# Batched lattice, convolution and gate mix, then a quantised residual convolution

A Trainium2 kernel in Tile, and a series of changes to it. Each change is traced through the code, then its result is given.

The kernel normalises 32 images into DRAM scratch and works in groups of `GB` = 4: `lattice` runs 15 logistic map steps per channel while `nca`, `gate` and the next group's `normalise` are interleaved as generators by `together` and `both`. PE runs the matmuls in code order in that phase, and the other engines' work is ordered by Tile through tile dependencies and slot reuse. `gate` mixes the two branches, stores rows to `y_s` and gathers statistics per image. The last phase loads each `y_s[b]` as 19 blocks of 16 rows by 8 channels, quantises it into `qt`, convolves with `qw` in PSUM, adds `y` back and stores the result. Rows outside the image are zeroed in scratch from `borders`, and masks remove them where zero in `y` is not zero after normalisation.

## The inputs

The reference program's inputs, by name, type and shape:

~~~text
x: float32 [32, 8, 256, 256]
L0_conv_K_local: float32 [8, 1, 3, 3]
L0_conv_Wp: float32 [128, 8, 3, 3]
L0_conv_bp: float32 [128]
L0_conv_Wu: float32 [8, 128, 1, 1]
L0_conv_bu: float32 [8]
L0_conv_Wg1: float32 [8, 24, 3, 3]
L0_conv_bg1: float32 [8]
L0_conv_Wg2: float32 [8, 8, 1, 1]
L0_conv_bg2: float32 [8]
L1_conv_weight: float32 [8, 8, 3, 3]
L1_conv_bias: float32 [8]
~~~

## The kernel

This version passes the check below.

~~~python
from contextlib import ExitStack
import numpy as np
import concourse.bass as bass
import concourse.tile as tile
from concourse import mybir
from concourse._compat import with_exitstack
F32 = mybir.dt.float32
BF16 = mybir.dt.bfloat16
F32R = mybir.dt.float32r
AF = mybir.ActivationFunctionType
ALU = mybir.AluOpType
AX = mybir.AxisListType
DRAM = bass.MemoryType.DRAM
PSUM = bass.MemoryType.PSUM
P = 128
C = 8
H = W = 256
HID = 128
R_CML, EPS_CML, BETA, STEPS = 3.9, 0.3, 0.15, 15
GN_EPS = 1e-5
MAX_Q = 127.0
ROUND = 1.5 * 2.0**23
NB = 19
STEP = 14
PW = W + 2
PROWS = 268
ROW = 2 * C * PW
R4 = 32
NT = 9
TSTEP = 28
NJ = W // 4
GB = 4
NBUF = 3 * GB
FLOOR = -1.0e12
K_M, K_A, K_B, K_MASK, K_JUNK, K_GRP = 0, 384, 512, 640, 644, 646
K_COLS = 650
def _constants():
    r, c = np.arange(P) // C, np.arange(P) % C
    k = np.zeros((P, K_COLS), np.float32)
    for dy in range(3):
        k[:, K_M + dy * P : K_M + (dy + 1) * P] = r[:, None] - r[None, :] == dy - 1
    n = 2 * H * W
    same = (c[:, None] // 2) == (c[None, :] // 2)
    mask_a = (r >= 1) & (r <= 14)
    mask_b = (r >= 1) & (r <= 4)
    k[:, K_A : K_A + P] = same * mask_a[:, None] * (18.0 * W / n)
    k[:, K_B : K_B + P] = same * mask_b[:, None] * (1.0 * W / n)
    k[:, K_MASK + 0] = mask_a
    k[:, K_MASK + 1] = mask_b
    k[:, K_MASK + 2] = r >= 1
    k[:, K_MASK + 3] = r <= 4
    q = np.arange(P) // R4
    k[:, K_JUNK + 0] = q >= 1
    k[:, K_JUNK + 1] = q == 0
    for g in range(4):
        k[:, K_GRP + g] = c // 2 == g
    return k
def _patches(kl):
    q, r = np.arange(P) // R4, 2 * (np.arange(P) % 16) + np.arange(P) // 16 % 2
    dq, ky = q[:, None] - q[None, :], r[:, None] - r[None, :] + 1
    upper = (q >= 2)[:, None] & np.ones((P, P), bool)
    kxs = [dq + 2, dq, np.where(upper, dq - 2, dq + 4)]
    out, centre = np.zeros((P, kl.shape[0], 3, P), np.float32), np.zeros((P, 3, P), np.float32)
    for i, kx in enumerate(kxs):
        ok = (kx >= 0) & (kx <= 2) & (ky >= 0) & (ky <= 2)
        for c in range(kl.shape[0]):
            out[:, c, i, :] = np.where(ok, kl[c][ky.clip(0, 2), kx.clip(0, 2)], 0.0)
        centre[:, i, :] = (kx == 1) & (ky == 1)
    return out, centre
@with_exitstack
def kernel_body(
    ctx: ExitStack,
    tc: tile.TileContext,
    x: bass.AP,
    konst: bass.AP,
    kloc: bass.AP,
    kcen: bass.AP,
    wp: bass.AP,
    wu: bass.AP,
    wg1: bass.AP,
    wg2: bass.AP,
    w1: bass.AP,
    bp: bass.AP,
    bvec: bass.AP,
    out: bass.AP,
):
    nc = tc.nc
    B = x.shape[0]
    V, S, G, T = nc.vector, nc.scalar, nc.gpsimd, nc.tensor
    def dram_ap(t, offset, dims):
        return bass.AP(t.tensor, t.offset + offset, dims)
    cp = ctx.enter_context(tc.tile_pool(name="const", bufs=1))
    dp = ctx.enter_context(tc.tile_pool(name="scratch", bufs=1, space=DRAM))
    masks = cp.tile([P, 4], F32, name="masks")
    sel_a = cp.tile([P, P], F32, name="sel_a")
    sel_b = cp.tile([P, P], F32, name="sel_b")
    avg = cp.tile([P, P], F32, name="avg")
    mhalf = cp.tile([P, 4], F32, name="mhalf")
    lw = cp.tile([P, C, 3, P], F32, name="lw")
    junk = cp.tile([P, 2], F32, name="junk")
    grp = cp.tile([P, 4], F32, name="grp")
    mean_x = cp.tile([P, B, 4], F32, name="mean_x")
    rstd_x = cp.tile([P, B, 4], F32, name="rstd_x")
    gw = cp.tile([P, 9, P], F32, name="gw")
    gw2 = cp.tile([P, P], F32, name="gw2")
    qw = cp.tile([P, 3, P], BF16, name="qw")
    wp_hi = cp.tile([P, 3, HID], F32R, name="wp_hi")
    wp_lo = cp.tile([P, 3, HID], F32R, name="wp_lo")
    wu_z = cp.tile([HID, 56], F32, name="wu_z")
    bp_sb = cp.tile([P, 1], F32, name="bp_sb")
    bv = cp.tile([P, 4], F32, name="bv")
    sw = cp.tile([P, 1], F32, name="sw")
    mean_y = cp.tile([P, B], F32, name="mean_y")
    rstd_y = cp.tile([P, B], F32, name="rstd_y")
    dev_y = cp.tile([P, B], F32, name="dev_y")
    zt = cp.tile([P, 64], F32, name="zt")
    xp_s = [dp.tile([PROWS, 2, C, PW], F32, name=f"xp_s{i}") for i in range(NBUF)]
    xq_s = [dp.tile([C, H, 4, NJ], F32, name=f"xq_s{i}") for i in range(NBUF)]
    cm_s = [dp.tile([PROWS, C, W], F32, name=f"cm_s{i}") for i in range(NBUF)]
    nc_s = [dp.tile([PROWS, C, W], F32, name=f"nc_s{i}") for i in range(NBUF)]
    y_s = [dp.tile([PROWS, C, W], F32, name=f"y_s{b}") for b in range(B)]
    with tc.tile_pool(name="prep", bufs=1) as pp, tc.tile_pool(name="prep2", bufs=2) as pp2:
        kt = pp.tile([P, K_COLS], F32, name="kt")
        nc.sync.dma_start(kt, konst)
        nc.sync.dma_start(lw, kloc)
        kc = pp.tile([P, 3, P], F32, name="kc")
        nc.sync.dma_start(kc, kcen)
        g1 = pp.tile([P, 216], F32, name="g1")
        nc.sync.dma_start(g1, wg1)
        g2 = pp.tile([P, C], F32, name="g2")
        nc.sync.dma_start(g2, wg2)
        wl = pp.tile([P, 72], F32, name="wl")
        nc.sync.dma_start(wl, w1)
        wp32 = pp.tile([P, 3, HID], F32, name="wp32")
        nc.sync.dma_start(wp32, wp)
        V.tensor_copy(wp_hi, wp32)
        V.tensor_tensor(wp_lo, wp32, wp_hi.bitcast(F32), ALU.subtract)
        G.memset(wu_z, 0.0)
        nc.sync.dma_start(wu_z[:, 24:32], wu)
        nc.sync.dma_start(bp_sb, bp)
        nc.sync.dma_start(bv, bvec)
        G.memset(zt, 0.0)
        borders = []
        for t, n, w in (
            *((t, 2 * C, PW) for t in xp_s),
            *((t, C, W) for t in (*nc_s[:GB], *cm_s[:GB], *nc_s[GB:], *cm_s[GB:], *y_s)),
        ):
            k = 64 if w == W else 43
            for row, m in ((0, 1), (257, 5), (262, 5), (267, 1)):
                borders.append(
                    (
                        dram_ap(t, row * n * w, [[w, m * n], [k, w // k], [1, k]]),
                        zt[: m * n, :k].unsqueeze(1).to_broadcast([m * n, w // k, k]),
                    )
                )
        for _ in range(4 * GB):
            nc.scalar.dma_start(*borders.pop(0))
        V.tensor_copy(masks, kt[:, K_MASK : K_MASK + 4])
        V.tensor_copy(junk, kt[:, K_JUNK : K_JUNK + 2])
        V.tensor_copy(grp, kt[:, K_GRP : K_GRP + 4])
        V.tensor_copy(sel_a, kt[:, K_A : K_A + P])
        V.tensor_copy(sel_b, kt[:, K_B : K_B + P])
        G.memset(avg, 1.0 / P)
        G.memset(mhalf, -0.5)
        lin = -R_CML * (1.0 - BETA)
        V.tensor_scalar(kc, kc, lin * (1.0 - EPS_CML), None, ALU.mult)
        for c in range(C):
            V.scalar_tensor_tensor(lw[:, c], lw[:, c], lin * EPS_CML, kc, ALU.mult, ALU.add)
        def blocks(dst, src, off):
            for dy in range(3):
                t = kt[:, K_M + dy * P : K_M + (dy + 1) * P].rearrange("p (r o) -> p r o", o=C)
                w = src[:, off(dy) : off(dy) + C].unsqueeze(1).to_broadcast([P, 16, C])
                if dy == 0:
                    V.tensor_tensor(dst.rearrange("p (r o) -> p r o", o=C), t, w, ALU.mult)
                else:
                    tmp = pp2.tile([P, P], F32, name="tmp", tag="tmp")
                    V.tensor_tensor(tmp.rearrange("p (r o) -> p r o", o=C), t, w, ALU.mult)
                    V.tensor_tensor(dst, dst, tmp, ALU.add)
        for s in range(3):
            for dx in range(3):
                blocks(gw[:, s * 3 + dx, :], g1, lambda dy: ((s * 3 + dy) * 3 + dx) * C)
        V.tensor_tensor(
            gw2.rearrange("p (r o) -> p r o", o=C),
            kt[:, K_M + P : K_M + 2 * P].rearrange("p (r o) -> p r o", o=C),
            g2.unsqueeze(1).to_broadcast([P, 16, C]),
            ALU.mult,
        )
        wmax = pp.tile([P, 1], F32, name="wmax")
        V.tensor_reduce(wmax, wl, AX.X, ALU.max, apply_absolute_value=True)
        wall = pp.tile([P, 1], F32, name="wall")
        G.partition_all_reduce(wall, wmax, P, bass.bass_isa.ReduceOp.max)
        V.reciprocal(sw, wall)
        V.tensor_scalar(sw, sw, MAX_Q, None, ALU.mult)
        V.tensor_scalar(wl, wl, sw, None, ALU.mult)
        V.tensor_scalar(wl, wl, ROUND, ROUND, ALU.add, ALU.subtract)
        V.tensor_scalar(wl, wl, MAX_Q, -MAX_Q, ALU.min, ALU.max)
        for dx in range(3):
            t32 = pp2.tile([P, P], F32, name="t32", tag="t32")
            blocks(t32, wl, lambda dy: (dy * 3 + dx) * C)
            V.tensor_copy(qw[:, dx, :], t32)
    with ExitStack() as one:
        one.enter_context(tc.manual_schedule(engines={mybir.EngineType.PE}))
        pool = lambda name, bufs, **kw: one.enter_context(
            tc.tile_pool(name=name, bufs=bufs, reuse_waits="tile", **kw)
        )
        hp, xp, sp2, gp, bp2 = pool("hp", 12), pool("xp", 4), pool("sp2", 1), pool("gp", 3), pool("bp2", 2)
        st, imp, wk, wk1, np_ = pool("st", 2), pool("imp", 3), pool("wk", 2), pool("wk1", 2), pool("np", 1)
        ps_c, ps_a = pool("ps_c", 6, space=PSUM), pool("ps_a", 2, space=PSUM)
        fixed = lambda shape, name, dt=F32: np_.tile(shape, dt, name=name)
        hi, lo = fixed([P, 2, 2, PW], "hi", F32R), fixed([P, 2, 2, PW], "lo", F32R)
        xnbs = [fixed([P, 2, PW], f"xnb{i}") for i in range(2)]
        cmbs = [fixed([P, 2, PW], f"cmb{i}") for i in range(3)]
        nbs = [fixed([P, 2, PW], f"nb{i}") for i in range(3)]
        for t in (hi, lo):
            for w in (0, PW - 1):
                G.memset(t[:, :, :, w].bitcast(F32), 0.0)
        for t in (*xnbs, *cmbs, *nbs):
            for w in (0, PW - 1):
                G.memset(t[:, :, w], 0.0)
        TU = 2 * NT
        m_a = [fixed([P, TU, NJ + 2], f"m_a{i}") for i in range(2)]
        m_b = [fixed([P, TU, NJ + 1], f"m_b{i}") for i in range(2)]
        d_a = [fixed([P, TU, NJ], f"d_a{i}") for i in range(4)]
        d_b = [fixed([P, TU, NJ + 1], f"d_b{i}") for i in range(4)]
        for t in m_a:
            G.memset(t[:, :, 0], 0.0)
            G.memset(t[:, :, NJ + 1], 0.0)
        for t in d_b:
            G.memset(t[:, :, 0], 0.0)
            G.memset(t[:, :, NJ], 0.0)
        def normalise(jobs):
            def begin(b, gs):
                xrs = []
                for g in gs:
                    xr = xp.tile([P, 2, 2, W], F32, name="xr", tag="xr")
                    nc.sync.dma_start(
                        xr.rearrange("p c h w -> p (c h) w"),
                        dram_ap(x, (b * C + 2 * g) * H * W, [[W, P], [P * W, 4], [1, W]]),
                    )
                    xrs.append(xr)
                return b, gs, xrs
            def take(b, gs, xrs):
                mv = st.tile([P, 2, 2], F32, name="mv", tag="mv")
                stats = st.tile([P, 2, 2, 6], F32, name="stats", tag="stats")
                for i, xr in enumerate(xrs):
                    for j in range(2):
                        V.bn_stats(stats[:, i, j, :], xr[:, j].rearrange("p h w -> p (h w)"))
                    V.bn_aggr(mv[:, i, :], stats[:, i].rearrange("p j s -> p (j s)"))
                return b, gs, xrs, mv
            def scale(b, gs, xrs, mv):
                n = len(gs)
                m = mean_x[:, b, gs[0] : gs[0] + n]
                pm = ps_c.tile([P, 512], F32, name="pm", tag="pt")
                T.matmul(pm[:, 0:n], avg, mv[:, :n, 0], start=True, stop=True)
                V.tensor_copy(m, pm[:, 0:n])
                e = st.tile([P, 2], F32, name="e", tag="e")[:, :n]
                V.tensor_tensor(e, mv[:, :n, 0], m, ALU.subtract)
                V.tensor_tensor(e, e, e, ALU.mult)
                V.tensor_tensor(e, e, mv[:, :n, 1], ALU.add)
                return e
            def stores(b, g, xq):
                for h in range(2):
                    nc.sync.dma_start(
                        dram_ap(xq_s[b % NBUF], (2 * g * H + P * h) * W, [[W, P], [H * W, 2], [1, W]]),
                        xq[:, :, h].rearrange("p c q j -> p c (q j)"),
                    )
                for h in range(2):
                    for j, src in enumerate((hi, lo)):
                        nc.sync.dma_start(
                            dram_ap(
                                xp_s[b % NBUF],
                                (1 + P * h) * ROW + (C * j + 2 * g) * PW,
                                [[ROW, P], [PW, 2], [1, PW]],
                            ),
                            src.bitcast(F32)[:, :, h, :],
                        )
                ready.add((b, g))
            def end(b, gs, xrs, e):
                n = len(gs)
                pv = ps_c.tile([P, 512], F32, name="pv", tag="pt")
                T.matmul(pv[:, 0:n], avg, e, start=True, stop=True)
                rstd = rstd_x[:, b, gs[0] : gs[0] + n]
                V.tensor_scalar(rstd, pv[:, 0:n], GN_EPS, None, ALU.add)
                G.tensor_tensor(rstd, rstd, mhalf[:, 0:n], ALU.pow)
                for g, xr in zip(gs, xrs):
                    flat = xr.rearrange("p c h w -> p (c h w)")
                    V.tensor_scalar(
                        flat, flat, mean_x[:, b, g : g + 1], rstd_x[:, b, g : g + 1],
                        ALU.subtract, ALU.mult,
                    )
                    xq = sp2.tile([P, 2, 2, 4, NJ], F32, name="xq", tag="xq")
                    S.activation(
                        xq.rearrange("p c h q j -> p (c h) q j"),
                        xr.rearrange("p c h (j q) -> p (c h) q j", q=4),
                        AF.Copy,
                    )
                    inner = lambda t: t[:, :, :, 1 : 1 + W]
                    V.tensor_copy(inner(hi), xr)
                    G.tensor_tensor(inner(lo), xr, inner(hi).bitcast(F32), ALU.subtract)
                    yield 0.5
                    stores(b, g, xq)
                    yield 0.5
            ahead = None
            for job in [*jobs, None]:
                now = begin(*job) if job else None
                yield 0.5
                if ahead:
                    e = scale(*ahead)
                    yield 1.0
                    yield from end(*ahead[:3], e)
                ahead = take(*now) if job else None
                yield 0.5
        NG = B // GB
        ready = set()
        def lattice(g):
            def load(u):
                c, out, dmas = u % C, [], []
                assert all((u // C * GB + i, c // 2) in ready for i in range(GB))
                for s in range(2):
                    i = (2 * u + s) % 4
                    da, db = d_a[i], d_b[i]
                    for k in range(2):
                        src = xq_s[((u // C) * GB + 2 * s + k) % NBUF]
                        ts = slice(NT * k, NT * k + NT)
                        for i in range(8):
                            q, odd = divmod(i, 2)
                            dims = [[2 * W, 16], [TSTEP * W, NT], [1, NJ]]
                            dmas.append(
                                (
                                    da[16 * i : 16 * i + 16, ts, :],
                                    dram_ap(src, (c * H + odd) * W + q * NJ, dims),
                                )
                            )
                    dmas.append((db[R4:, :, 0:NJ], da[: P - R4, :, :]))
                    dmas.append((db[:R4, :, 1 : 1 + NJ], da[P - R4 :, :, :]))
                    out.append((da, db))
                return out, dmas
            def begin(ds, ts):
                (da, _), (_, db) = ds
                V.scalar_tensor_tensor(
                    m_a[0][:, ts, 1 : 1 + NJ], da[:, ts, :], 1.0, da[:, ts, :], ALU.subtract, ALU.mult
                )
                V.scalar_tensor_tensor(m_b[1][:, ts, :], db[:, ts, :], 1.0, db[:, ts, :], ALU.subtract, ALU.mult)
                for t in (*ds[0], *ds[1]):
                    S.activation(t[:, ts, :], t[:, ts, :], AF.Copy, scale=BETA)
            def store(b, c, fmt, t, k):
                dmas = []
                for q in range(4):
                    o = 1 if fmt == "b" and q == 0 else 0
                    phase = (q if fmt == "a" else (q + 3) % 4) * NJ
                    for odd in range(2):
                        part = R4 * q + 16 * odd
                        dst = dram_ap(
                            cm_s[b % NBUF],
                            ((3 + odd) * C + c) * W + phase,
                            [[2 * C * W, 14], [TSTEP * C * W, NT], [1, NJ]],
                        )
                        dmas.append((dst, t[part + 1 : part + 15, NT * k : NT * k + NT, o : o + NJ]))
                qs = ((0, 4, 0, 0),) if fmt == "a" else ((0, 1, 3, 1), (1, 4, 0, 0))
                for i, row, tile_ in ((0, 0, 0), (15, H - 2, NT - 1)):
                    for q0, q1, phase, o in qs:
                        dst = dram_ap(
                            cm_s[b % NBUF],
                            ((1 + row) * C + c) * W + phase * NJ,
                            [[NJ, q1 - q0], [C * W, 2], [1, NJ]],
                        )
                        dmas.append(
                            (dst, t[R4 * q0 + i : R4 * q1 : 16, NT * k + tile_, o : o + NJ])
                        )
                return dmas
            def background(n):
                for _ in range(min(n, len(later))):
                    nc.sync.dma_start(*later.pop(0))
                    n -= 1
                    issued[0] += 1
                if g == 0 and units.keys() - {0}:
                    for _ in range(min(n, len(borders))):
                        nc.sync.dma_start(*borders.pop(0))
            def exchange(t, k):
                above, below = slice(NT * k, NT * k + NT - 1), slice(NT * k + 1, NT * k + NT)
                nc.sync.dma_start(t[0::16, below, :], t[14::16, above, :])
                nc.sync.dma_start(t[15::16, above, :], t[1::16, below, :])
            tiles = [slice(6 * i, 6 * i + 6) for i in range(3)]
            if g == 0:
                units[0], dmas = load(0)
                for d in dmas:
                    nc.sync.dma_start(*d)
                for ts in tiles:
                    begin(units[0], ts)
            for c in range(C):
                u = g * C + c
                ds = units[u]
                for step in range(STEPS):
                    if step == 7 and u + 1 < NG * C:
                        units[u + 1], dmas = load(u + 1)
                        later.extend(dmas)
                    if step == STEPS - 1:
                        background(len(later))
                    for i, ts in enumerate(tiles):
                        jobs = []
                        for s in range(2):
                            a2b = (step + s) % 2 == 0
                            n = NJ + 1 if a2b else NJ
                            pt = ps_c.tile([P, 512], F32, name="pt", tag="pt")
                            jobs.append((s, a2b, n, pt[:, : 6 * n].rearrange("p (t j) -> p t j", j=n)))
                        for part in range(3):
                            for s, a2b, n, pt in jobs:
                                own = m_a[s][:, ts, 1 : 2 + NJ] if a2b else m_b[s][:, ts, 0:NJ]
                                beside = m_a[s][:, ts, 0 : 1 + NJ] if a2b else m_b[s][:, ts, 1 : 1 + NJ]
                                low = a2b == (part != 1)
                                half = slice(0, 64) if low else slice(64, P)
                                k = 2 if part == 2 else 0 if a2b else 1
                                T.matmul(
                                    pt[half], lw[:, c, k, half], beside if part == 2 else own,
                                    start=part < 2, stop=part > 0,
                                )
                        for s, a2b, n, pt in jobs:
                            gt = gp.tile([P, 6 * (NJ + 1)], F32, name="gt", tag="gt")
                            gt = gt[:, : 6 * n].rearrange("p (t j) -> p t j", j=n)
                            d = ds[s][1 if a2b else 0]
                            V.scalar_tensor_tensor(gt, pt, FLOOR, d[:, ts, :], ALU.max, ALU.add)
                            if step == STEPS - 1:
                                V.tensor_scalar(d[:, ts, :], gt, 0.0001, 1.0 - 0.0001, ALU.max, ALU.min)
                                continue
                            to = m_b[s][:, ts, :] if a2b else m_a[s][:, ts, 1 : 1 + NJ]
                            V.scalar_tensor_tensor(to, gt, 1.0, gt, ALU.subtract, ALU.mult)
                            if a2b:
                                edge = m_b[s][:, ts, 0 : NJ + 1 : NJ]
                                G.tensor_tensor(
                                    edge, edge, junk.unsqueeze(1).to_broadcast([P, 6, 2]), ALU.mult
                                )
                        for s, a2b, n, pt in jobs:
                            for k in range(2):
                                if i != k + 1:
                                    continue
                                if step == STEPS - 1:
                                    b = g * GB + 2 * s + k
                                    later.extend(store(b, c, "b" if a2b else "a", ds[s][1 if a2b else 0], k))
                                elif not a2b:
                                    exchange(m_a[s], k)
                        if step == STEPS - 1 and u + 1 in units:
                            begin(units[u + 1], ts)
                        background(3)
                    yield 5.91
            stored[g] = issued[0] + len(later)
            if g == NG - 1:
                background(len(later))
        ROWS = ((2, 4, 10, 12, 3, 5, 11, 13), (1, 6, 8, 14, 7, 9))
        FIRST, LAST = (2, 4, 10, 12), (1, 7, 9, 14)
        RUNS = (
            (((2, 4, 0),), ((10, 4, 0),)),
            (((6, 2, 0), (1, 1, 2)), ((8, 2, 0), (14, 1, 2))),
        )
        def rows(b, p, part):
            im = imp.tile([P, 2, 4, PW], F32R, name="im", tag="im")
            if p == 9:
                for q in range(2):
                    nc.sync.dma_start(
                        im.bitcast(F32)[64 * q : 64 * q + 48, 0, :2, :],
                        dram_ap(xp_s[b % NBUF], (252 + 2 * q) * ROW, [[PW, 48], [ROW, 2], [1, PW]]),
                    )
                return im
            for q, runs in enumerate(RUNS[part]):
                for first, n, at in runs:
                    for k in range(2):
                        nc.sync.dma_start(
                            im.bitcast(F32)[64 * q : 64 * q + 48, k, at : at + n, :],
                            dram_ap(
                                xp_s[b % NBUF],
                                (28 * p + STEP * k + first - 1) * ROW,
                                [[PW, 48], [ROW, n], [1, PW]],
                            ),
                        )
            return im
        loaded = {}
        def nca(b):
            def hidden(pair):
                phs = [ps_c.tile([P, 512], F32, name="ph", tag="pt") for _ in pair]
                n = pair[0].shape[1] * W
                for dx in range(3):
                    for w in (wp_hi, wp_lo):
                        for i, (ph, rhs) in enumerate(zip(phs, pair)):
                            T.matmul(
                                ph[:, :n].rearrange("p (h w) -> p h w", w=W),
                                w[64 * i : 64 * i + 48, dx, :],
                                rhs[:, :, dx : dx + W],
                                start=(dx == 0 and w is wp_hi),
                                stop=(dx == 2 and w is wp_lo),
                            )
                hs = []
                for ph in phs:
                    h = hp.tile([P, 512], F32, name="h", tag="h")
                    S.activation(h[:, :n], ph[:, :n], AF.Relu, bias=bp_sb)
                    hs.append(h)
                return hs
            def place(acc, rr, h, cols, first, last):
                g, i = rr // 4, rr % 4
                T.matmul(
                    acc[32 * g : 32 * g + 32, :cols], wu_z[:, 24 - 8 * i : 56 - 8 * i], h,
                    start=first, stop=last,
                )
            def products(acc, part, hs):
                for rr in ROWS[part]:
                    place(acc, rr, hs[rr], 512, rr in FIRST, rr in LAST)
            pend = done = None
            def drain():
                acc, p, part, hs = pend
                products(acc, part, hs)
                if part == 1:
                    o = wk.tile([P, 2, W], F32, name="nca", tag="nca", bufs=3)
                    S.activation(
                        o, acc.rearrange("p (k w) -> p k w", w=W), AF.Sigmoid, bias=bv[:, 2:3]
                    )
                    return (
                        dram_ap(
                            nc_s[b % NBUF],
                            (2 * STEP * p + 1) * C * W,
                            [[W, STEP * C], [STEP * C * W, 2], [1, W]],
                        ),
                        o[C : 15 * C],
                    )
            ahead = loaded.pop(b, None) or rows(b, 0, 0)
            for p in range(9):
                for part in range(2):
                    im = ahead
                    ahead = rows(b, p + part, 1 - part)
                    hs = {}
                    for i in range(4 - part):
                        two = hidden([im[64 * q : 64 * q + 48, :, i, :] for q in range(2)])
                        for q, runs in enumerate(RUNS[part]):
                            first, n, at = runs[0] if i < runs[0][1] else runs[1]
                            hs[first + i - at] = two[q]
                        if i == 1 and pend:
                            if done:
                                nc.sync.dma_start(*done)
                            done = drain()
                            pend = None
                            yield 4.8
                        elif i == 1 or i == 3 - part:
                            yield 1.4 * (i % 2 + 1)
                    if part == 0:
                        acc = ps_a.tile([P, 512], F32, name="acc", tag="acc")
                    pend = (acc, p, part, hs)
            im = ahead
            if all((b + 1, g) in ready for g in range(4)):
                loaded[b + 1] = rows(b + 1, 0, 0)
            two = hidden([im[64 * q : 64 * q + 48, 0, :2, :] for q in range(2)])
            yield 1.4
            if done:
                nc.sync.dma_start(*done)
            nc.sync.dma_start(*drain())
            yield 2.0
            acc = ps_a.tile([P, 512], F32, name="acc", tag="acc")
            for rr in (1, 4, 2, 3):
                i = rr - 1
                place(acc, rr, two[i // 2][:, (i % 2) * W : (i % 2) * W + W], W, rr in (1, 4), rr in (3, 4))
            o = wk.tile([P, 2, W], F32, name="nca", tag="nca", bufs=3)
            S.activation(o[:40, 0, :], acc[:40, :W], AF.Sigmoid, bias=bv[:40, 2:3])
            nc.sync.dma_start(dram_ap(nc_s[b % NBUF], 253 * C * W, [[W, 4 * C], [1, W]]), o[C : 5 * C, 0, :])
            yield 0.5
        def scales(b):
            sc = st.tile([P, 4], F32, name="sc", tag="sc")
            pick = st.tile([P, 4], F32, name="pick", tag="pick")
            for i, t in enumerate((mean_x, rstd_x)):
                V.tensor_tensor(pick, t[:, b, :], grp, ALU.mult)
                V.tensor_reduce(sc[:, i : i + 1], pick, AX.X, ALU.add)
            for i in range(2):
                V.tensor_tensor(sc[:, 2 + i : 3 + i], sc[:, 0:1], masks[:, 2 + i : 3 + i], ALU.mult)
            return sc
        def stage(b, p, sc):
            k0, n = 2 * p, (2 if p < 9 else 1)
            xnb, cmb, nb = xnbs[p % 2], cmbs[(10 * b + p) % 3], nbs[(10 * b + p) % 3]
            nc.sync.dma_start(
                nb[:, :n, 1 : 1 + W],
                dram_ap(nc_s[b % NBUF], STEP * k0 * C * W, [[W, P], [STEP * C * W, n], [1, W]]),
            )
            cq = bp2.tile([P, 2, W], F32, name="cq", tag="cq")
            nc.sync.dma_start(
                cq[:, :n, :],
                dram_ap(cm_s[b % NBUF], STEP * k0 * C * W, [[W, P], [STEP * C * W, n], [1, W]]),
            )
            xb = bp2.tile([P, 2, W], F32, name="xb", tag="xb", bufs=3)
            if p in (0, 9):
                G.memset(xb, 0.0)
            for k in range(n):
                r0, r1_ = (1 if k0 + k == 0 else 0), (16 if k0 + k < NB - 1 else 5)
                nc.sync.dma_start(
                    xb[r0 * C : r1_ * C, k, :],
                    dram_ap(
                        x,
                        b * C * H * W + (STEP * (k0 + k) - 1 + r0) * W,
                        [[W, r1_ - r0], [H * W, C], [1, W]],
                    ),
                )
            return xnb, xb, cmb, nb, cq, k0, n, sc
        def arrange(xnb, xb, cmb, nb, cq, k0, n, sc):
            for k in range(n):
                G.tensor_copy(
                    cmb[:, k, 1 : 1 + W].rearrange("p (j q) -> p j q", q=4),
                    cq[:, k, :].rearrange("p (q j) -> p j q", q=4),
                )
            for k in range(n):
                i = 2 if k0 + k == 0 else 3 if k0 + k == NB - 1 else 0
                V.tensor_scalar(
                    xnb[:, k, 1 : 1 + W], xb[:, k, :], sc[:, i : i + 1], sc[:, 1:2],
                    ALU.subtract, ALU.mult,
                )
            d = wk1.tile([P, 2, W], F32, name="d", tag="d")
            nin = nb[:, :n, 1 : 1 + W]
            G.tensor_tensor(d[:, :n, :], cmb[:, :n, 1 : 1 + W], nin, ALU.subtract)
            G.tensor_tensor(xb[:, :n, :], xb[:, :n, :], nin, ALU.add)
            return xnb, cmb, nb, d, xb
        staged = {}
        def begin_gate(b):
            sc = scales(b)
            return sc, stage(b, 0, sc)
        def gate(b):
            st_a = st.tile([P, 9, 6], F32, name="st_a", tag="st_a")
            st_b = st.tile([P, 6], F32, name="st_b", tag="st_b")
            mx = st.tile([P, 10], F32, name="mx", tag="mx")
            mn = st.tile([P, 10], F32, name="mn", tag="mn")
            def finish(p, r1, d, f):
                k0, n = 2 * p, (2 if p < 9 else 1)
                cols = n * W
                three = lambda t: t[:, :cols].rearrange("p (k w) -> p k w", w=W)
                pg = ps_c.tile([P, 512], F32, name="pg", tag="pt")
                for half in (slice(0, 64), slice(64, P)):
                    T.matmul(pg[half, :cols], gw2[:, half], r1[:, :cols], start=True, stop=True)
                gt = wk.tile([P, 512], F32, name="gate", tag="gate", bufs=3)
                S.activation(gt[:, :cols], pg[:, :cols], AF.Sigmoid, bias=bv[:, 1:2])
                y = gt
                V.tensor_tensor(three(y), three(gt), d[:, :n, :], ALU.mult)
                V.tensor_tensor(three(y), three(y), f[:, :n, :], ALU.add)
                rows = STEP if p < 9 else 4
                to_store = (
                    dram_ap(
                        y_s[b], (STEP * k0 + 1) * C * W, [[W, rows * C], [STEP * C * W, n], [1, W]]
                    ),
                    three(y)[C : C + rows * C],
                )
                V.bn_stats(st_a[:, p, :] if p < 9 else st_b, y[:, :cols])
                V.tensor_reduce(mx[:, p : p + 1], y[:, :cols], AX.X, ALU.max)
                V.tensor_reduce(mn[:, p : p + 1], y[:, :cols], AX.X, ALU.min)
                return to_store
            last = done = None
            if b not in staged:
                staged[b] = begin_gate(b)
                yield 2.0
                staged[b] = staged[b][0], arrange(*staged[b][1])
            sc, ahead = staged.pop(b)
            for p in range(10):
                n = 2 if p < 9 else 1
                xnb, cmb, nb, d, f = ahead
                pa = ps_a.tile([P, 512], F32, name="pa", tag="acc")
                three = pa[:, : n * W].rearrange("p (k w) -> p k w", w=W)
                i = 0
                for s, t in ((0, xnb), (1, cmb), (2, nb)):
                    if s == 2 and p < 9:
                        ahead = arrange(*ahead)
                    elif s == 2 and b + 1 in staged:
                        staged[b + 1] = staged[b + 1][0], arrange(*staged[b + 1][1])
                    for dx in range(3):
                        for half in (slice(0, 64), slice(64, P)):
                            T.matmul(
                                three[half], gw[:, s * 3 + dx, half], t[:, :n, dx : dx + W],
                                start=(i == 0), stop=(i == 8),
                            )
                        i += 1
                    if s == 0 and last:
                        if done:
                            nc.sync.dma_start(*done)
                        done = finish(*last)
                    if s == 0 and p < 9:
                        ahead = stage(b, p + 1, sc)
                    elif s == 0 and (b + 1) % GB:
                        staged[b + 1] = begin_gate(b + 1)
                    if s == 1 and sums:
                        sums.pop(0)()
                    if s == 2:
                        r1 = wk.tile([P, 512], F32, name="r1", tag="r1")
                        S.activation(r1[:, : n * W], pa[:, : n * W], AF.Relu, bias=bv[:, 0:1])
                        last = (p, r1, d, f)
                    yield 3.5 if s == 0 and p else 2.6
            if done:
                nc.sync.dma_start(*done)
            done = finish(*last)
            yield 0.9
            nc.sync.dma_start(*done)
            ma = st.tile([P, 2], F32, name="ma", tag="ma")
            mb = st.tile([P, 2], F32, name="mb", tag="mb")
            e = st.tile([P, 2], F32, name="e2", tag="e2")
            m, rstd = mean_y[:, b : b + 1], rstd_y[:, b : b + 1]
            def total(a, c):
                pm = ps_c.tile([P, 512], F32, name="pm", tag="pt")
                T.matmul(pm[:, 0:1], sel_a, a, start=True, stop=False)
                T.matmul(pm[:, 0:1], sel_b, c, start=False, stop=True)
                return pm[:, 0:1]
            def gather():
                V.bn_aggr(ma, st_a.rearrange("p k s -> p (k s)"))
                V.bn_aggr(mb, st_b)
            def means():
                V.tensor_copy(m, total(ma[:, 0:1], mb[:, 0:1]))
                for i, t in enumerate((ma, mb)):
                    V.tensor_tensor(e[:, i : i + 1], t[:, 0:1], m, ALU.subtract)
                    V.tensor_tensor(e[:, i : i + 1], e[:, i : i + 1], e[:, i : i + 1], ALU.mult)
                    V.tensor_tensor(e[:, i : i + 1], e[:, i : i + 1], t[:, 1:2], ALU.add)
            def deviations():
                V.tensor_scalar(rstd, total(e[:, 0:1], e[:, 1:2]), GN_EPS, None, ALU.add)
                G.tensor_tensor(rstd, rstd, mhalf[:, 0:1], ALU.pow)
                d = st.tile([P, 6], F32, name="dv", tag="dv")
                V.tensor_reduce(d[:, 0:1], mx[:, 0:9], AX.X, ALU.max)
                V.tensor_reduce(d[:, 1:2], mn[:, 0:9], AX.X, ALU.min)
                V.tensor_copy(d[:, 2:3], mx[:, 9:10])
                V.tensor_copy(d[:, 3:4], mn[:, 9:10])
                V.tensor_scalar(d[:, 0:4], d[:, 0:4], m, None, ALU.subtract)
                for i in range(2):
                    lo_, hi_ = d[:, 2 * i + 1 : 2 * i + 2], d[:, 2 * i : 2 * i + 1]
                    V.tensor_scalar(lo_, lo_, -1.0, None, ALU.mult)
                    V.tensor_tensor(d[:, 4 + i : 5 + i], hi_, lo_, ALU.max)
                    V.tensor_tensor(
                        d[:, 4 + i : 5 + i], d[:, 4 + i : 5 + i], masks[:, i : i + 1], ALU.mult
                    )
                V.tensor_tensor(d[:, 4:5], d[:, 4:5], d[:, 5:6], ALU.max)
                V.tensor_tensor(dev_y[:, b : b + 1], d[:, 4:5], rstd, ALU.mult)
            sums.extend((gather, means, deviations))
        def chain(*gens):
            for gen in gens:
                yield from gen
        def together(main, t_main, filler, t_filler):
            done_m = done_f = 0.0
            for w in main:
                done_m += w
                while filler and done_f * t_main < done_m * t_filler:
                    try:
                        done_f += next(filler)
                    except StopIteration:
                        filler = None
            if filler:
                for _ in filler:
                    pass
        def both(a, t_a, b, t_b):
            done_a = done_b = 0.0
            while a or b:
                if b is None or a and done_a * t_b <= done_b * t_a:
                    w = next(a, None)
                    if w is None:
                        a = None
                        continue
                    done_a += w
                else:
                    w = next(b, None)
                    if w is None:
                        b = None
                        continue
                    done_b += w
                yield w
        def prep(g, groups=((0, 1), (2, 3))):
            return normalise([(b, gs) for gs in groups for b in range(g * GB, g * GB + GB)])
        def images(f, g):
            for b in range(g * GB, g * GB + GB):
                yield from f(b)
        units, later, issued, stored, sums = {}, [], [0], {}, []
        def after(g, gen):
            while issued[0] < stored[g]:
                yield 4.0
            yield from gen
        T_NCA, T_GATE, T_PREP, T_LATTICE = 520.0, 340.0, 34.0, 8 * 45 * 1.97
        for _ in prep(0, ((0,),)):
            pass
        for g in range(NG):
            fill, t = images(nca, g), T_NCA
            if g:
                fill, t = both(fill, t, after(g - 1, images(gate, g - 1)), T_GATE), t + T_GATE
            if g + 1 < NG:
                fill, t = both(fill, t, prep(g + 1), T_PREP), t + T_PREP
            if g == 0:
                fill, t = chain(prep(0, ((1,), (2, 3))), fill), t + 30.0
            together(lattice(g), T_LATTICE, fill, t)
            while borders:
                nc.sync.dma_start(*borders.pop(0))
        for _ in images(gate, NG - 1):
            pass
        while sums:
            sums.pop(0)()
    with ExitStack() as two:
        two.enter_context(tc.manual_schedule())
        pool = lambda name, bufs, **kw: two.enter_context(
            tc.tile_pool(name=name, bufs=bufs, reuse_waits="tile", **kw)
        )
        tp, qp, op, sp, yp = pool("tp", 2), pool("qp", 1), pool("op", 4), pool("sp", 1), pool("yp", 4)
        ps = pool("ps", 8, space=PSUM)
        def load(b):
            y = yp.tile([P, NB, W], F32, name="yb", tag="yb")
            (nc.sync if b < 4 else nc.scalar).dma_start(
                y, dram_ap(y_s[b], 0, [[W, P], [STEP * C * W, NB], [1, W]])
            )
            return y
        ys = {b: load(b) for b in range(4)}
        gmax = sp.tile([P, 1], F32, name="gmax")
        V.tensor_reduce(gmax, dev_y, AX.X, ALU.max)
        gall = sp.tile([P, 1], F32, name="gall")
        G.partition_all_reduce(gall, gmax, P, bass.bass_isa.ReduceOp.max)
        sx = sp.tile([P, 1], F32, name="sx")
        V.reciprocal(sx, gall)
        V.tensor_scalar(sx, sx, MAX_Q, None, ALU.mult)
        inv = sp.tile([P, 1], F32, name="inv")
        V.tensor_tensor(inv, sx, sw, ALU.mult)
        V.reciprocal(inv, inv)
        qs = sp.tile([P, B], F32, name="qs")
        V.tensor_scalar(qs, rstd_y, sx, None, ALU.mult)
        qwm = sp.tile([P, 2, 3, P], BF16, name="qwm")
        for i in range(2):
            V.tensor_scalar(qwm[:, i], qw, masks[:, 2 + i : 3 + i], None, ALU.mult)
        qt = [[qp.tile([P, n, PW], BF16, name=f"qt{i}{j}") for j, n in enumerate((10, 9))] for i in range(2)]
        for t in (*qt[0], *qt[1]):
            G.memset(t[:, :, 0], 0.0)
            G.memset(t[:, :, PW - 1], 0.0)
        HALVES = ((0, 10), (10, NB))
        def scaled(b, y, h):
            h0, h1 = HALVES[h]
            t = tp.tile([P, 10, W], F32, name="tq", tag="tq")[:, : h1 - h0, :]
            V.tensor_scalar(
                t, y[:, h0:h1, :], mean_y[:, b : b + 1], qs[:, b : b + 1], ALU.subtract, ALU.mult
            )
            V.tensor_scalar(t, t, ROUND, ROUND - MAX_Q, ALU.add, ALU.max)
            return t
        def quantised(b, t, h):
            for k0, k1 in ((0, 10),) if h == 0 else ((0, 8), (8, 9)):
                V.tensor_scalar(
                    qt[b % 2][h][:, k0:k1, 1 : 1 + W], t[:, k0:k1, :], ROUND + MAX_Q, ROUND,
                    ALU.min, ALU.subtract,
                )
        def convolved(b, h):
            h0, h1 = HALVES[h]
            o = op.tile([P, 10, W], F32, name="ob", tag="ob")
            for k0 in range(0, h1 - h0, 2):
                n = min(2, h1 - h0 - k0)
                pt = ps.tile([P, 512], F32, name="pt2", tag="pt2")
                pt = pt[:, : n * W].rearrange("p (k w) -> p k w", w=W)
                runs = [(0, n, qw)]
                if h0 + k0 == 0:
                    runs = [(0, 1, qwm[:, 0]), (1, n, qw)]
                elif h0 + k0 == NB - 1:
                    runs = [(0, 1, qwm[:, 1])]
                for i, j, w in runs:
                    for dx in range(3):
                        T.matmul(
                            pt[:, i:j, :], w[:, dx, :],
                            qt[b % 2][h][:, k0 + i : k0 + j, dx : dx + W],
                            start=(dx == 0), stop=(dx == 2),
                        )
                S.activation(o[:, k0 : k0 + n, :], pt, AF.Identity, bias=bv[:, 3:4], scale=inv)
            return o
        def store(queue, b, o, h, ks):
            for k in ks:
                rows = STEP if k < NB - 1 else 4
                queue.dma_start(
                    dram_ap(out, b * C * H * W + STEP * k * W, [[W, rows], [H * W, C], [1, W]]),
                    o[C : C + rows * C, k - HALVES[h][0], :],
                )
        last = None
        for b in range(B + 1):
            if b < B:
                y = ys[b]
                ts = [scaled(b, y, h) for h in range(2)]
                for h in range(2):
                    quantised(b, ts[h], h)
            if last:
                i, os_ = last
                yi = ys.pop(i)
                for h, (h0, h1) in enumerate(HALVES):
                    o = os_[h][:, : h1 - h0, :]
                    V.tensor_tensor(o, o, yi[:, h0:h1, :], ALU.add)
                store(nc.sync, i, os_[0], 0, range(0, 10))
                store(nc.sync, i, os_[1], 1, range(10, 13))
            done = last
            if b < B:
                last = b, [convolved(b, h) for h in range(2)]
            if done:
                i, os_ = done
                store(nc.scalar, i, os_[1], 1, range(13, NB))
                if i + 4 < B:
                    ys[i + 4] = load(i + 4)
def kernel(
    x, L0_conv_K_local, L0_conv_Wp, L0_conv_bp, L0_conv_Wu, L0_conv_bu, L0_conv_Wg1, L0_conv_bg1,
    L0_conv_Wg2, L0_conv_bg2, L1_conv_weight, L1_conv_bias,
):
    import concourse.bacc as bacc
    from concourse.bass_utils import run_bass_kernel_spmd
    a = np.asarray
    rep = lambda v: np.tile(v, (16, 1))
    kloc, kcen = _patches(a(L0_conv_K_local).reshape(C, 3, 3))
    wg1 = a(L0_conv_Wg1).reshape(C, 3, C, 3, 3).transpose(2, 1, 3, 4, 0).reshape(C, 216)
    w1 = a(L1_conv_weight).transpose(1, 2, 3, 0).reshape(C, 72)
    w24 = a(L0_conv_Wp).transpose(2, 1, 3, 0)
    wp = np.zeros((P, 3, HID), np.float32)
    for q in (0, 64):
        wp[q : q + 48] = np.stack([w24, w24], axis=1).reshape(48, 3, HID)
    bvec = np.stack([a(L0_conv_bg1), a(L0_conv_bg2), a(L0_conv_bu), a(L1_conv_bias)], axis=1)
    ins = {
        "x": a(x),
        "konst": _constants(),
        "kloc": kloc,
        "kcen": kcen,
        "wp": wp,
        "wu": a(L0_conv_Wu).reshape(C, HID).T,
        "wg1": rep(wg1),
        "wg2": rep(a(L0_conv_Wg2).reshape(C, C).T),
        "w1": rep(w1),
        "bp": a(L0_conv_bp).reshape(HID, 1),
        "bvec": rep(bvec),
    }
    ins = {k: np.ascontiguousarray(v) for k, v in ins.items()}
    nc = bacc.Bacc("TRN2", target_bir_lowering=False, num_devices=1)
    aps = [
        nc.dram_tensor(f"in_{k}_dram", v.shape, mybir.dt.from_np(v.dtype), kind="ExternalInput").ap()
        for k, v in ins.items()
    ]
    aps.append(nc.dram_tensor("out_0_dram", a(x).shape, F32, kind="ExternalOutput").ap())
    with tile.TileContext(nc) as tc:
        kernel_body(tc, *aps)
    r = run_bass_kernel_spmd(nc, [{f"in_{k}_dram": v for k, v in ins.items()}], core_ids=[0])
    return r.results[0]["out_0_dram"]
~~~

## The check

Each version is built for the chip and then run in the instruction-level simulator with its race detector on. The run must end, and the outputs must be finite and agree with the reference within bounds. A version can fail by a data race (a PSUM bank conflict among them), a semaphore race, a deadlock, NaN or inf, wrong values, a read of memory that it has not written, or a refusal by the build. The simulator fills memory that was never written with NaN and refuses most reads of bytes that still belong to an earlier tile. Tile gives a tile its slot at its first write; tiles of one tag take their slots in the order in which the code first writes them, while other ready work may be reordered; a deadlock over slots is found when the kernel is built.

## Change 1, to the kernel above

~~~diff
--- before.py
+++ after.py
@@ -837,18 +837,11 @@
                 n = min(2, h1 - h0 - k0)
                 pt = ps.tile([P, 512], F32, name="pt2", tag="pt2")
                 pt = pt[:, : n * W].rearrange("p (k w) -> p k w", w=W)
-                runs = [(0, n, qw)]
-                if h0 + k0 == 0:
-                    runs = [(0, 1, qwm[:, 0]), (1, n, qw)]
-                elif h0 + k0 == NB - 1:
-                    runs = [(0, 1, qwm[:, 1])]
-                for i, j, w in runs:
-                    for dx in range(3):
-                        T.matmul(
-                            pt[:, i:j, :], w[:, dx, :],
-                            qt[b % 2][h][:, k0 + i : k0 + j, dx : dx + W],
-                            start=(dx == 0), stop=(dx == 2),
-                        )
+                for dx in range(3):
+                    T.matmul(
+                        pt, qw[:, dx, :], qt[b % 2][h][:, k0 : k0 + n, dx : dx + W],
+                        start=(dx == 0), stop=(dx == 2),
+                    )
                 S.activation(o[:, k0 : k0 + n, :], pt, AF.Identity, bias=bv[:, 3:4], scale=inv)
             return o
         def store(queue, b, o, h, ks):
~~~

The change drops the `qwm` weights from `convolved`, so every pair of row blocks is multiplied by `qw` in three matmuls that cover the whole of `pt`. Two things are to be checked: whether the rows of `qt` outside the image add zero to the outputs of the first and last blocks, and whether each `pt` is cleared once and then sums all three `dx` terms.

`borders` writes zero into row 0 and rows 257 to 267 of each `y_s`. `load` puts row `STEP * k + r` at block k, row r, so block 0 has row 0 at r = 0 and block 18 has row 257 at r = 5. `scaled` computes `(y - mean_y) * qs` on every row, so a zero there becomes -mean·qs, which its added `ROUND` rounds and `quantised` keeps. `finish` builds y as x plus a mix of `cmb` and `nb` that lies between 0 and 1, so the mean is pushed away from zero. With `qw` unmasked, output r = 1 of block 0, image row 0, sums rows 0, 1 and 2, and output r = 4 of block 18, image row 255, sums rows 3, 4 and 5. Each takes in one padding row that is not zero.

Each `pt` is a fresh bank of at most 512 fp32 columns. `start=(dx == 0)` covers all `n * W` of them and the next two matmuls add, so the sums are complete. They are complete sums of wrong padding, and the first and last image rows come out wrong.

Verdict: it gives wrong values.

Result: the version gave wrong values.

~~~text
output 0 (32, 8, 256, 256): relative error 9.990e-02 (under 2e-2 is asked for); farthest at (30, 7, 0, 0): -2.450873374938965 for 0.4717368483543396
~~~

## Change 2, to the kernel above

~~~diff
--- before.py
+++ after.py
@@ -651,6 +651,10 @@
             for p in range(10):
                 n = 2 if p < 9 else 1
                 xnb, cmb, nb, d, f = ahead
+                if last:
+                    if done:
+                        nc.sync.dma_start(*done)
+                    done = finish(*last)
                 pa = ps_a.tile([P, 512], F32, name="pa", tag="acc")
                 three = pa[:, : n * W].rearrange("p (k w) -> p k w", w=W)
                 i = 0
@@ -666,10 +670,6 @@
                                 start=(i == 0), stop=(i == 8),
                             )
                         i += 1
-                    if s == 0 and last:
-                        if done:
-                            nc.sync.dma_start(*done)
-                        done = finish(*last)
                     if s == 0 and p < 9:
                         ahead = stage(b, p + 1, sc)
                     elif s == 0 and (b + 1) % GB:
@@ -806,81 +806,42 @@
         inv = sp.tile([P, 1], F32, name="inv")
         V.tensor_tensor(inv, sx, sw, ALU.mult)
         V.reciprocal(inv, inv)
-        qs = sp.tile([P, B], F32, name="qs")
-        V.tensor_scalar(qs, rstd_y, sx, None, ALU.mult)
-        qwm = sp.tile([P, 2, 3, P], BF16, name="qwm")
-        for i in range(2):
-            V.tensor_scalar(qwm[:, i], qw, masks[:, 2 + i : 3 + i], None, ALU.mult)
-        qt = [[qp.tile([P, n, PW], BF16, name=f"qt{i}{j}") for j, n in enumerate((10, 9))] for i in range(2)]
-        for t in (*qt[0], *qt[1]):
-            G.memset(t[:, :, 0], 0.0)
-            G.memset(t[:, :, PW - 1], 0.0)
-        HALVES = ((0, 10), (10, NB))
-        def scaled(b, y, h):
-            h0, h1 = HALVES[h]
-            t = tp.tile([P, 10, W], F32, name="tq", tag="tq")[:, : h1 - h0, :]
-            V.tensor_scalar(
-                t, y[:, h0:h1, :], mean_y[:, b : b + 1], qs[:, b : b + 1], ALU.subtract, ALU.mult
-            )
-            V.tensor_scalar(t, t, ROUND, ROUND - MAX_Q, ALU.add, ALU.max)
-            return t
-        def quantised(b, t, h):
-            for k0, k1 in ((0, 10),) if h == 0 else ((0, 8), (8, 9)):
+        qs = sp.tile([P, 3, B], F32, name="qs")
+        V.tensor_scalar(qs[:, 0, :], rstd_y, sx, None, ALU.mult)
+        V.tensor_scalar(qs[:, 1, :], qs[:, 0, :], masks[:, 2:3], None, ALU.mult)
+        V.tensor_scalar(qs[:, 2, :], qs[:, 0, :], masks[:, 3:4], None, ALU.mult)
+        qt = [qp.tile([P, NB, PW], BF16, name=f"qt{i}", tag=f"qt{i}", bufs=1) for i in range(2)]
+        for t in qt:
+            V.memset(t[:, :, 0], 0.0)
+            V.memset(t[:, :, PW - 1], 0.0)
+        for b in range(B):
+            y = ys.pop(b)
+            t = tp.tile([P, NB, W], F32, name="tq", tag="tq")
+            for k0, k1, i in ((0, 1, 1), (1, NB - 1, 0), (NB - 1, NB, 2)):
                 V.tensor_scalar(
-                    qt[b % 2][h][:, k0:k1, 1 : 1 + W], t[:, k0:k1, :], ROUND + MAX_Q, ROUND,
-                    ALU.min, ALU.subtract,
+                    t[:, k0:k1, :], y[:, k0:k1, :], mean_y[:, b : b + 1], qs[:, i, b : b + 1],
+                    ALU.subtract, ALU.mult,
                 )
-        def convolved(b, h):
-            h0, h1 = HALVES[h]
-            o = op.tile([P, 10, W], F32, name="ob", tag="ob")
-            for k0 in range(0, h1 - h0, 2):
-                n = min(2, h1 - h0 - k0)
+            V.tensor_scalar(t, t, ROUND, ROUND, ALU.add, ALU.subtract)
+            q = qt[b % 2]
+            V.tensor_scalar(q[:, :, 1 : 1 + W], t, MAX_Q, -MAX_Q, ALU.min, ALU.max)
+            o = op.tile([P, NB, W], F32, name="ob", tag="ob")
+            for p in range(10):
+                k0, n = 2 * p, (2 if p < 9 else 1)
                 pt = ps.tile([P, 512], F32, name="pt2", tag="pt2")
                 pt = pt[:, : n * W].rearrange("p (k w) -> p k w", w=W)
-                runs = [(0, n, qw)]
-                if h0 + k0 == 0:
-                    runs = [(0, 1, qwm[:, 0]), (1, n, qw)]
-                elif h0 + k0 == NB - 1:
-                    runs = [(0, 1, qwm[:, 1])]
-                for i, j, w in runs:
-                    for dx in range(3):
-                        T.matmul(
-                            pt[:, i:j, :], w[:, dx, :],
-                            qt[b % 2][h][:, k0 + i : k0 + j, dx : dx + W],
-                            start=(dx == 0), stop=(dx == 2),
-                        )
+                for dx in range(3):
+                    T.matmul(pt, qw[:, dx, :], q[:, k0 : k0 + n, dx : dx + W], start=(dx == 0), stop=(dx == 2))
                 S.activation(o[:, k0 : k0 + n, :], pt, AF.Identity, bias=bv[:, 3:4], scale=inv)
-            return o
-        def store(queue, b, o, h, ks):
-            for k in ks:
+            if b + 3 < B:
+                ys[b + 3] = load(b + 3)
+            V.tensor_tensor(o, o, y, ALU.add)
+            for k in range(NB):
                 rows = STEP if k < NB - 1 else 4
-                queue.dma_start(
+                nc.sync.dma_start(
                     dram_ap(out, b * C * H * W + STEP * k * W, [[W, rows], [H * W, C], [1, W]]),
-                    o[C : C + rows * C, k - HALVES[h][0], :],
+                    o[C : C + rows * C, k, :],
                 )
-        last = None
-        for b in range(B + 1):
-            if b < B:
-                y = ys[b]
-                ts = [scaled(b, y, h) for h in range(2)]
-                for h in range(2):
-                    quantised(b, ts[h], h)
-            if last:
-                i, os_ = last
-                yi = ys.pop(i)
-                for h, (h0, h1) in enumerate(HALVES):
-                    o = os_[h][:, : h1 - h0, :]
-                    V.tensor_tensor(o, o, yi[:, h0:h1, :], ALU.add)
-                store(nc.sync, i, os_[0], 0, range(0, 10))
-                store(nc.sync, i, os_[1], 1, range(10, 13))
-            done = last
-            if b < B:
-                last = b, [convolved(b, h) for h in range(2)]
-            if done:
-                i, os_ = done
-                store(nc.scalar, i, os_[1], 1, range(13, NB))
-                if i + 4 < B:
-                    ys[i + 4] = load(i + 4)
 def kernel(
     x, L0_conv_K_local, L0_conv_Wp, L0_conv_bp, L0_conv_Wu, L0_conv_bu, L0_conv_Wg1, L0_conv_bg1,
     L0_conv_Wg2, L0_conv_bg2, L1_conv_weight, L1_conv_bias,
~~~

The change calls `finish` before `pa` is allocated, and rewrites the last phase as one loop over images with `NB`-row tiles, masked `qs` scales and loads at `b + 3`. Two things are to be checked: whether `load(b + 3)` can get a `yb` slot where it stands among the reads of `y`, and whether the `tq`, `ob`, `yb` and `qt` buffers fit in SBUF beside the constants.

`ys = {b: load(b) for b in range(4)}` is unchanged and fills the four `yb` slots. At b = 0 the loop loads image 3 again; the tile it replaces in `ys` has no reader, so its slot is free once its own load is done. From b = 1 on, `load(b + 3)` takes the slot of image b - 1, whose last reader, `V.tensor_tensor(o, o, y, ALU.add)`, stands in the previous iteration. That place holds.

A `[P, NB, W]` F32 tile takes 19 × 256 × 4 = 19,456 bytes, 19 KiB per partition. Tag `tq` has 2 (38 KiB), `ob` has 4 (76) and `yb` has 4 (76); two `qt` of 19 × 258 × 2 bytes add 19.1. The sum is 209.1 KiB. The Trainium skill, on SBUF, gives 224 KiB per partition, about 208 usable. The constants stay open as well: `lw` alone is 12 KiB, and all of them about 24. In the order `tp, qp, op, sp, yp`, 208 - 24 - 38 - 19 - 76 leaves 51 KiB at most when `yp` asks for 76, so the allocation is refused.

Verdict: the build refuses it.

Result: the version was refused by the build.

~~~text
ValueError: Not enough space for pool "yp" with 76 kb per partition, max_allocated=0 in MemoryType.SB. There was 49.84375 kb per partition left
  Pool allocated at kernel.py:787
  line 882, in kernel: kernel_body(tc, *aps)
~~~

## Change 3, to the kernel above

~~~diff
--- before.py
+++ after.py
@@ -651,6 +651,10 @@
             for p in range(10):
                 n = 2 if p < 9 else 1
                 xnb, cmb, nb, d, f = ahead
+                if last:
+                    if done:
+                        nc.sync.dma_start(*done)
+                    done = finish(*last)
                 pa = ps_a.tile([P, 512], F32, name="pa", tag="acc")
                 three = pa[:, : n * W].rearrange("p (k w) -> p k w", w=W)
                 i = 0
@@ -666,10 +670,6 @@
                                 start=(i == 0), stop=(i == 8),
                             )
                         i += 1
-                    if s == 0 and last:
-                        if done:
-                            nc.sync.dma_start(*done)
-                        done = finish(*last)
                     if s == 0 and p < 9:
                         ahead = stage(b, p + 1, sc)
                     elif s == 0 and (b + 1) % GB:
@@ -806,11 +806,10 @@
         inv = sp.tile([P, 1], F32, name="inv")
         V.tensor_tensor(inv, sx, sw, ALU.mult)
         V.reciprocal(inv, inv)
-        qs = sp.tile([P, B], F32, name="qs")
-        V.tensor_scalar(qs, rstd_y, sx, None, ALU.mult)
-        qwm = sp.tile([P, 2, 3, P], BF16, name="qwm")
-        for i in range(2):
-            V.tensor_scalar(qwm[:, i], qw, masks[:, 2 + i : 3 + i], None, ALU.mult)
+        qs = sp.tile([P, 3, B], F32, name="qs")
+        V.tensor_scalar(qs[:, 0, :], rstd_y, sx, None, ALU.mult)
+        V.tensor_scalar(qs[:, 1, :], qs[:, 0, :], masks[:, 2:3], None, ALU.mult)
+        V.tensor_scalar(qs[:, 2, :], qs[:, 0, :], masks[:, 3:4], None, ALU.mult)
         qt = [[qp.tile([P, n, PW], BF16, name=f"qt{i}{j}") for j, n in enumerate((10, 9))] for i in range(2)]
         for t in (*qt[0], *qt[1]):
             G.memset(t[:, :, 0], 0.0)
@@ -818,18 +817,19 @@
         HALVES = ((0, 10), (10, NB))
         def scaled(b, y, h):
             h0, h1 = HALVES[h]
-            t = tp.tile([P, 10, W], F32, name="tq", tag="tq")[:, : h1 - h0, :]
-            V.tensor_scalar(
-                t, y[:, h0:h1, :], mean_y[:, b : b + 1], qs[:, b : b + 1], ALU.subtract, ALU.mult
-            )
+            t = tp.tile([P, 10, W], F32, name="tq", tag="tq")
+            for k0, k1, i in ((0, 1, 1), (1, NB - 1, 0), (NB - 1, NB, 2)):
+                k0, k1 = max(k0, h0), min(k1, h1)
+                if k0 < k1:
+                    V.tensor_scalar(
+                        t[:, k0 - h0 : k1 - h0, :], y[:, k0:k1, :], mean_y[:, b : b + 1],
+                        qs[:, i, b : b + 1], ALU.subtract, ALU.mult,
+                    )
+            t = t[:, : h1 - h0, :]
             V.tensor_scalar(t, t, ROUND, ROUND - MAX_Q, ALU.add, ALU.max)
             return t
         def quantised(b, t, h):
-            for k0, k1 in ((0, 10),) if h == 0 else ((0, 8), (8, 9)):
-                V.tensor_scalar(
-                    qt[b % 2][h][:, k0:k1, 1 : 1 + W], t[:, k0:k1, :], ROUND + MAX_Q, ROUND,
-                    ALU.min, ALU.subtract,
-                )
+            V.tensor_scalar(qt[b % 2][h][:, :, 1 : 1 + W], t, ROUND + MAX_Q, ROUND, ALU.min, ALU.subtract)
         def convolved(b, h):
             h0, h1 = HALVES[h]
             o = op.tile([P, 10, W], F32, name="ob", tag="ob")
@@ -837,18 +837,11 @@
                 n = min(2, h1 - h0 - k0)
                 pt = ps.tile([P, 512], F32, name="pt2", tag="pt2")
                 pt = pt[:, : n * W].rearrange("p (k w) -> p k w", w=W)
-                runs = [(0, n, qw)]
-                if h0 + k0 == 0:
-                    runs = [(0, 1, qwm[:, 0]), (1, n, qw)]
-                elif h0 + k0 == NB - 1:
-                    runs = [(0, 1, qwm[:, 1])]
-                for i, j, w in runs:
-                    for dx in range(3):
-                        T.matmul(
-                            pt[:, i:j, :], w[:, dx, :],
-                            qt[b % 2][h][:, k0 + i : k0 + j, dx : dx + W],
-                            start=(dx == 0), stop=(dx == 2),
-                        )
+                for dx in range(3):
+                    T.matmul(
+                        pt, qw[:, dx, :], qt[b % 2][h][:, k0 : k0 + n, dx : dx + W],
+                        start=(dx == 0), stop=(dx == 2),
+                    )
                 S.activation(o[:, k0 : k0 + n, :], pt, AF.Identity, bias=bv[:, 3:4], scale=inv)
             return o
         def store(queue, b, o, h, ks):
~~~

The change calls `finish` before `pa` is allocated, and moves the edge masks of the last phase from the weights `qwm` into the scales `qs`. Two things are to be checked: whether the rows outside the image reach `qt` as zero in the first and last blocks, and whether the `r1`, `d` and `f` that `finish` reads at its new place still hold the previous block.

`scaled` multiplies block 0 by `qs[:, 1]`, masked with `r >= 1`, and block 18 by `qs[:, 2]`, masked with `r <= 4`. Block 0 holds image row -1 at r = 0; block 18 starts at image row 251, so row 256 is r = 5. `y` is zero from `borders` on the masked rows, hence finite, and the product is 0. Adding `ROUND`, the two clamps and subtracting `ROUND` give exactly 0. The clipped ranges are 0:1 and 1:10 for h = 0, then 10:18 and 18:19 for h = 1, so each block that `t[:, : h1 - h0, :]` keeps is scaled once. Plain `qw` then sums zeros there.

`last = (p, r1, d, f)` is built while `d` and `f` still name block p; the unpack of `ahead` rebinds names and leaves the tuple alone. Tag `d` has 2 slots, for p and p + 1, and its next write is `arrange` at `s == 2`, after `finish`. Tag `xb` has 3, and block p + 2 is staged after `finish`. Tag `r1` has 2. The `pg` matmuls need `r1`, which needs `pa` from matmuls issued earlier on PE and a slot whose `pg` readers are earlier on PE too.

Verdict: it passes the check.

Result: the version passed the check.

## Change 4, to the kernel above

~~~diff
--- before.py
+++ after.py
@@ -783,15 +783,14 @@
         while sums:
             sums.pop(0)()
     with ExitStack() as two:
-        two.enter_context(tc.manual_schedule())
         pool = lambda name, bufs, **kw: two.enter_context(
             tc.tile_pool(name=name, bufs=bufs, reuse_waits="tile", **kw)
         )
-        tp, qp, op, sp, yp = pool("tp", 2), pool("qp", 1), pool("op", 4), pool("sp", 1), pool("yp", 4)
-        ps = pool("ps", 8, space=PSUM)
+        tp, qp, op, sp, yp = pool("tp", 1), pool("qp", 2), pool("op", 2), pool("sp", 1), pool("yp", 4)
+        ps = pool("ps", 4, space=PSUM)
         def load(b):
             y = yp.tile([P, NB, W], F32, name="yb", tag="yb")
-            (nc.sync if b < 4 else nc.scalar).dma_start(
+            (nc.sync if b < 3 else nc.scalar).dma_start(
                 y, dram_ap(y_s[b], 0, [[W, P], [STEP * C * W, NB], [1, W]])
             )
             return y
~~~

The change removes `tc.manual_schedule()` from the last phase, alters the buffer counts of `tp`, `qp`, `op` and `ps`, and loads image 3 from the scalar queue. Two things are to be checked: whether the one `tq` slot is released by `quantised` before the second `scaled` needs it, and whether two `ob` slots are released by their stores before the next `convolved` writes them.

`ts = [scaled(b, y, h) for h in range(2)]` writes two `tq` tiles before either `quantised` in the code, and `tp` now has one slot. The second `scaled` waits until the first tile is released. Its only remaining reader is `quantised(b, ts[0], 0)`, which writes `qt[b % 2][0]`, last read by the matmuls of image b - 2. That call needs nothing from the second tile. With `tc.manual_schedule()` gone, ready work may pass waiting work, so it runs and frees the slot.

Two `ob` slots hold image b's halves. `convolved(b + 1, 0)` takes the first after its add and ten stores. `convolved(b + 1, 1)` needs the second, whose last readers, six stores for `range(13, NB)`, are written after it in the code. They depend only on the add, so they too go first. The four `pt2` banks drain as these activations proceed. Tile keeps accesses to one bank in order, so the two runs in a first block do not mix. SBUF needs 10 + 38.3 + 20 + 76 KiB for `tq`, `qt`, `ob` and `yb`, which fits beside the constants.

Verdict: it passes the check.

Result: the version passed the check.

## Change 5, on top of change 3

~~~diff
--- before.py
+++ after.py
@@ -651,10 +651,6 @@
             for p in range(10):
                 n = 2 if p < 9 else 1
                 xnb, cmb, nb, d, f = ahead
-                if last:
-                    if done:
-                        nc.sync.dma_start(*done)
-                    done = finish(*last)
                 pa = ps_a.tile([P, 512], F32, name="pa", tag="acc")
                 three = pa[:, : n * W].rearrange("p (k w) -> p k w", w=W)
                 i = 0
@@ -670,6 +666,10 @@
                                 start=(i == 0), stop=(i == 8),
                             )
                         i += 1
+                    if s == 0 and last:
+                        if done:
+                            nc.sync.dma_start(*done)
+                        done = finish(*last)
                     if s == 0 and p < 9:
                         ahead = stage(b, p + 1, sc)
                     elif s == 0 and (b + 1) % GB:
@@ -754,6 +754,20 @@
                         continue
                     done_b += w
                 yield w
+        def opening(jobs, g):
+            def ready_images():
+                for b in range(g * GB, g * GB + GB):
+                    while not all((b, i) in ready for i in range(4)):
+                        yield None
+                    yield from nca(b)
+            rest = ready_images()
+            for i, w in enumerate(normalise(jobs)):
+                yield w
+                if i % 3 == 2:
+                    w = next(rest)
+                    if w is not None:
+                        yield w
+            yield from rest
         def prep(g, groups=((0, 1), (2, 3))):
             return normalise([(b, gs) for gs in groups for b in range(g * GB, g * GB + GB)])
         def images(f, g):
@@ -768,13 +782,15 @@
         for _ in prep(0, ((0,),)):
             pass
         for g in range(NG):
-            fill, t = images(nca, g), T_NCA
+            if g == 0:
+                jobs = [(b, gs) for b in range(GB) for gs in ((1,), (2, 3))]
+                fill, t = opening(jobs, g), T_NCA + 30.0
+            else:
+                fill, t = images(nca, g), T_NCA
             if g:
                 fill, t = both(fill, t, after(g - 1, images(gate, g - 1)), T_GATE), t + T_GATE
             if g + 1 < NG:
                 fill, t = both(fill, t, prep(g + 1), T_PREP), t + T_PREP
-            if g == 0:
-                fill, t = chain(prep(0, ((1,), (2, 3))), fill), t + 30.0
             together(lattice(g), T_LATTICE, fill, t)
             while borders:
                 nc.sync.dma_start(*borders.pop(0))
~~~

The change returns `finish` to its place after the first matmuls of `pa`, and adds `opening`, which normalises the first images one by one while `nca` runs on those finished. Two things are to be checked: whether `ready` holds the needed group of all `GB` images whenever `load` asserts it, and whether `rows` reads `xp_s` only after all four groups of that image are stored.

`prep(0, ((0,),))` completes group 0 before the lattice, enough for `load(0)` and `load(1)`. `load(2)` comes after 22 steps, at filler weight 107; group 1 of image 3 is stored near 58. `ready_images` starts `nca(b)` only with all four groups in `ready`, which `stores` fills after its DMAs. Both places hold.

`opening` now runs inside `both` beside `prep(g + 1)`, so two `normalise` generators share the four `xr` slots of `xp`. With weights 550 and 34, `prep` begins image 4's pair when `done_a` is 0.5, image 5's pair at 16.6, and issues `scale` of image 4 at 24.4. Right after image 5's pair, `opening` begins image 2's group 1. Earlier `opening` tiles retire, and the two pairs hold all four slots.

PE keeps code order. At 32.1 comes `scale` of image 2; `end` of image 4 follows only past 40.4. That `scale` needs `take`, `take` needs the load, and the load needs a slot. Image 4's pair is freed only by `end`, whose `pv` matmul is behind that `scale`; image 5's pair is freed later still. The circle is closed.

Verdict: it deadlocks.

Result: the version deadlocked.

~~~text
DeadlockException: Deadlock detected!
Tile xr_998 (needed by I-999, InstDMACopy from kernel.py::236) is waiting for a slot of tag 'xr' (without tag= or offset=, a tile's tag is its name) of pool 'xp' (bufs=4); all of that tag's slots are held by xr_636, xr_638, xr_994, xr_996.
Tile im_1737 (needed by I-1738, InstDMACopy from kernel.py::466) is waiting for a slot of tag 'im' (without tag= or offset=, a tile's tag is its name) of pool 'imp' (bufs=3); all of that tag's slots are held by im_1057, im_1264, im_1509.
Tile xb_15206 (needed by I-15207, InstDMACopy from kernel.py::587) is waiting for a slot of tag 'xb' (without tag= or offset=, a tile's tag is its name) of pool 'bp2' (bufs=3); all of that tag's slots are held by xb_14428, xb_14556, xb_14923.
[cut]
~~~
